# A change to a kernel

A Trainium2 kernel in raw Bass for eight cores. Each change is traced through the code before it is run; then its result is given, and at the end why.

## The inputs

From the reference program:

~~~python
kernel_name = 'mk_recurrent_d1_jaxref_1024_0d6967'
def setup_inputs(seed: int = 0):
    np.random.seed(seed)
    _w = jnp.asarray
    def _L0_attn_setup():
        import jax, jax.numpy as jnp
        import numpy as np
        import math
        D_MODEL = 1024
        N_HEADS = 16
        D_HEAD = D_MODEL // N_HEADS
        DECAY_MAX = 0.99
        LN_EPS = 1e-05
        def _decay_mask(S):
            i = jnp.arange(S, dtype=jnp.float32)[:, None]
            j = jnp.arange(S, dtype=jnp.float32)[None, :]
            diff = i - j
            return jnp.where(diff >= 0, jnp.power(jnp.float32(DECAY_MAX), diff), 0.0)
        key = jax.random.key(seed)
        ks = jax.random.split(key, 12)
        B, S = (2, 2048)
        x = jax.random.normal(ks[0], (B, S, D_MODEL), dtype=jnp.float32)
        def w(k):
            return jax.random.normal(k, (D_MODEL, D_MODEL), dtype=jnp.float32) * 0.02
        return {'x': x, 'Wq': w(ks[1]), 'bq': jnp.zeros((D_MODEL,), jnp.float32), 'Wk': w(ks[2]), 'bk': jnp.zeros((D_MODEL,), jnp.float32), 'Wv': w(ks[3]), 'bv': jnp.zeros((D_MODEL,), jnp.float32), 'Wg': w(ks[4]), 'bg': jnp.zeros((D_MODEL,), jnp.float32), 'Wo': w(ks[5]), 'bo': jnp.zeros((D_MODEL,), jnp.float32), 'gamma': jnp.ones((D_MODEL,), jnp.float32), 'beta': jnp.zeros((D_MODEL,), jnp.float32)}
    _L0_attn_in = _L0_attn_setup()
    def _L0_ffn_setup():
        import jax, jax.numpy as jnp
        import numpy as np
        N_EMBD = 1024
        N_STATE = 4096
        key = jax.random.key(seed)
        k_x, k_w1, k_b1, k_w2, k_b2 = jax.random.split(key, 5)
        x = jax.random.normal(k_x, (4, 2048, N_EMBD), dtype=jnp.float32)
        w1 = jax.random.normal(k_w1, (N_EMBD, N_STATE), dtype=jnp.float32) * (1.0 / np.sqrt(N_EMBD))
        b1 = jax.random.normal(k_b1, (N_STATE,), dtype=jnp.float32) * 0.02
        w2 = jax.random.normal(k_w2, (N_STATE, N_EMBD), dtype=jnp.float32) * (1.0 / np.sqrt(N_STATE))
        b2 = jax.random.normal(k_b2, (N_EMBD,), dtype=jnp.float32) * 0.02
        return {'x': x, 'w1': w1, 'b1': b1, 'w2': w2, 'b2': b2}
    _L0_ffn_in = _L0_ffn_setup()
    _d = {
        "L0_attn_x": _L0_attn_in["x"],
        "L0_attn_Wq": _L0_attn_in["Wq"],
        "L0_attn_bq": _L0_attn_in["bq"],
        "L0_attn_Wk": _L0_attn_in["Wk"],
        "L0_attn_bk": _L0_attn_in["bk"],
        "L0_attn_Wv": _L0_attn_in["Wv"],
        "L0_attn_bv": _L0_attn_in["bv"],
        "L0_attn_Wg": _L0_attn_in["Wg"],
        "L0_attn_bg": _L0_attn_in["bg"],
        "L0_attn_Wo": _L0_attn_in["Wo"],
        "L0_attn_bo": _L0_attn_in["bo"],
        "L0_attn_gamma": _L0_attn_in["gamma"],
        "L0_attn_beta": _L0_attn_in["beta"],
        "L0_ffn_w1": _L0_ffn_in["w1"],
        "L0_ffn_b1": _L0_ffn_in["b1"],
        "L0_ffn_w2": _L0_ffn_in["w2"],
        "L0_ffn_b2": _L0_ffn_in["b2"],
    }
    _x0 = _d["L0_attn_x"]
    _d["L0_attn_x"] = jax.random.normal(jax.random.fold_in(jax.random.key(seed), 1), (2, 8192, 1024), dtype=_x0.dtype)
    del _x0
    return _d
~~~

## The kernel

This version passes the check below. Parts that the changes do not touch are left out, as marked.

~~~python
import numpy as np
import ml_dtypes
from contextlib import ExitStack
import concourse.bass as bass
import concourse.mybir as mybir
from concourse.bass_utils import run_bass_kernel_spmd
F32 = mybir.dt.float32
BF16 = mybir.dt.bfloat16
I32 = mybir.dt.int32
AF = mybir.ActivationFunctionType
ALU = mybir.AluOpType
D = 0.99
SEG = 2048
PRE = 3072
CH = 128
NC = SEG // CH
NPT = PRE // 128
NPP = NPT // 2
NSL = 8
DM = 1024
NDM = DM // 128
NH, DH = 16, 64
NP = NH // 2
DFF = 4096
NDH = DFF // 128
EPS = 1e-5
MAGIC = 0x5f3759df
D128 = float(D ** 128)
NGF = 4
UN = [(q, 0, 512) for q in range(2 * NC - 1)] + [(2 * NC - 1, 0, 256), (2 * NC - 1, 256, 256)]
UG = [0, 8, 16, 24, 33]
C_SQ, C_SUM, C_KD, C_EPS, C_BQ, C_BK, C_B1, C_MH, C_TRI, C_ID = 0, 26, 27, 28, 29, 37, 45, 77, 78, 206
C_IS = C_ID + 64
NCC = C_IS + NPT + 2
def build_nc():
    nc = bass.Bass("TRN2", target_bir_lowering=False, dynamic_dma_scratch_size=8192)
    xseg = nc.dram_tensor("xseg", [128, NC * DM], F32, kind="ExternalInput")
    cxp = nc.dram_tensor("cxp", [128, NCC + NPT * DM], F32, kind="ExternalInput")
    xpre = cxp[:, NCC:NCC + NPT * DM]
    Wq = nc.dram_tensor("Wq", [128, NDM * DM], F32, kind="ExternalInput")
    Wk = nc.dram_tensor("Wk", [128, NDM * DM], F32, kind="ExternalInput")
    Wv = nc.dram_tensor("Wv", [128, NDM * DM], F32, kind="ExternalInput")
    Wg = nc.dram_tensor("Wg", [128, NDM * DM], F32, kind="ExternalInput")
    Wo = nc.dram_tensor("Wo", [128, NDM * DM], F32, kind="ExternalInput")
    w1 = nc.dram_tensor("w1", [128, NDH * DM], F32, kind="ExternalInput")
    w2 = nc.dram_tensor("w2", [128, NDH * DM], F32, kind="ExternalInput")
    bkv = nc.dram_tensor("bkv", [128, 2 * DM], F32, kind="ExternalInput")
    bgb = nc.dram_tensor("bgb", [128, 3 * DM], F32, kind="ExternalInput")
    bob = nc.dram_tensor("bob", [128, DM], F32, kind="ExternalInput")
    b2b = nc.dram_tensor("b2b", [128, DM], F32, kind="ExternalInput")
    out = nc.dram_tensor("out", [SEG, DM], F32, kind="ExternalOutput")
    s_scr = nc.dram_tensor("s_scr", [SEG, DM], F32, kind="Internal")
    w1b = nc.dram_tensor("w1b", [128, 24 * DM], BF16, kind="Internal")
    w2b = nc.dram_tensor("w2b", [128, NDH * DM], BF16, kind="Internal")
    st = ExitStack()
    def SB(name, shape, dtype):
        return st.enter_context(nc.sbuf_tensor(name, shape, dtype))
    def PS(name, n):
        return st.enter_context(nc.psum_tensor(name, [128, n], F32))
    def SEM(name):
        return st.enter_context(nc.semaphore(name))
    W3 = SB("W3", [128, 24576], BF16)
    WGO = SB("WGO", [128, 16384], BF16)
    W1A = SB("W1A", [128, 8192], BF16)
    xnT = SB("xnT", [128, 16384], BF16)
    AB = SB("AB", [128, 16384], BF16)
    CHB = SB("CHB", [128, 2 * NCC + 16384], BF16)
    cS = CHB[:, 0:2 * NCC].bitcast(F32)
    HB = CHB[:, 2 * NCC:2 * NCC + 16384]
    EB = SB("EB", [128, 5120], F32)
    cB = SB("cB", [128, NPT], BF16)
    mcol = SB("mcol", [128, NDM], F32)
    bnst = SB("bnst", [128, 120], F32)
    mv = SB("mv", [128, 20], F32)
    mvp = SB("mvp", [128, 2 * NPT + 4], F32)
    rs = SB("rs", [128, NPT + 2], F32)
    scA = SB("scA", [128, NPT + NC], F32)
    biA = SB("biA", [128, NPT + NC], F32)
    vE = SB("vE", [128, 10], F32)
    d_wm, d_zz = SEM("warm_ready"), SEM("zeros_ready")
    nY = SB("nY", [128, 10], F32)
    nT = SB("nT", [128, 10], F32)
    zz = SB("zz", [128, 512], BF16)
    warm = SB("warm", [128, 1], F32)
    ident = cS[:, C_ID:C_ID + 64].bitcast(BF16)
    tri4 = cS[:, C_TRI:C_TRI + 128].unsqueeze(1).broadcast_to([128, 4, 128])
    def Wv_(dm, c0, n): return W3[:, 1024 * dm + c0:1024 * dm + c0 + n]
    def Wk_(dm, c0, n): return W3[:, 8192 + 1024 * dm + c0:8192 + 1024 * dm + c0 + n]
    def Wq_(dm, c0, n): return W3[:, 16384 + 1024 * dm + c0:16384 + 1024 * dm + c0 + n]
    def Wg_(dm, c0, n): return WGO[:, 1024 * dm + c0:1024 * dm + c0 + n]
    def Wo_(dm, c0, n): return WGO[:, 8192 + 1024 * dm + c0:8192 + 1024 * dm + c0 + n]
    def XH(j, c0, n):
        if j < 8:
            return W3[:, 16384 + 1024 * j + c0:16384 + 1024 * j + c0 + n]
        return WGO[:, 1024 * (j - 8) + c0:1024 * (j - 8) + c0 + n]
    def MS(at, c0, n): return W1A[:, 1024 * at + c0:1024 * at + c0 + n]
    def w1_(k, dm):
        if k < 8:
            return W1A[:, 1024 * k + 128 * dm:1024 * k + 128 * dm + 128]
        return W3[:, 1024 * (k - 8) + 128 * dm:1024 * (k - 8) + 128 * dm + 128]
    def w2_(lt, c0, n):
        if lt < 16:
            return WGO[:, 1024 * lt + c0:1024 * lt + c0 + n]
        return AB[:, 1024 * (lt - 16) + c0:1024 * (lt - 16) + c0 + n]
    def xnT_(dm, t0, n):
        return xnT[:, 2048 * dm + t0:2048 * dm + t0 + n]
    xnT3 = xnT[:, :].rearrange("p (d n) -> p d n", n=2048)
    MS3 = W1A[:, :].rearrange("p (b n) -> p b n", n=1024)
# ... lines 109 to 116 left out
    GG = AB[:, 14336:16384].bitcast(F32)
    xg = [HB[:, 4096:6144].bitcast(F32), HB[:, 6144:8192].bitcast(F32)]
    bkd = HB[:, 8192:9216]
    bvB = HB[:, 9216:10240]
    bgS = HB[:, 10240:12288].bitcast(F32)
    gmS = HB[:, 12288:14336].bitcast(F32)
# ... lines 123 to 127 left out
    S = EB[:, 3072:3584]
# ... lines 129 to 136 left out
    TP = [AB[:, 10240 + 1024 * k:11264 + 1024 * k] for k in range(6)] + [
        EB[:, 0:512].bitcast(BF16), EB[:, 512:1024].bitcast(BF16)]
    zS = sstg[0]
    mB = As
    b2S = EB[:, 3072:4096]
    zF = [EB[:, 0:512], EB[:, 512:1024]]
# ... lines 143 to 149 left out
    bank = [ring[0][:, :], ring[1][:, :], ring[2][:, :], ring[3][:, :],
            psc[:, 0:512], psc[:, 512:1024], pR[:, 0:512], pR[:, 512:1024]]
    (U_K0, U_K1, U_G0, U_G1, U_V0, U_V1, U_Q0, U_AT, U_Q1, U_XT, U_KT, U_O0, U_O1) = range(13)
    def slot(i, u):
        return (13 * i + u) % 4
    def hslot(k):
        return (13 * NC + (k + 4 if k < 2 else k + 5 if k < 3 else k + 7 if k < 6
                           else k + 8 if k < 7 else k + 10)) % 4
    l_bkv, l_bg, l_bo = SEM("bkv_in"), SEM("bgb_in"), SEM("bo_in")
# ... lines 159 to 169 left out
    l_out = [SEM("out0_stored"), SEM("out1_stored")]
    p_m = SEM("m_summed")
    p_tr = SEM("m_transposed")
    p_z = SEM("z_summed")
# ... lines 174 to 184 left out
    d_cb = SEM("cb_ready")
    d_pe = SEM("dve_prefix_evicted")
    d_zs, d_tp = SEM("z_ready"), SEM("tp_evicted")
# ... lines 188 to 193 left out
    a_xh = SEM("prefix_tiles")
    a_pe = SEM("act_prefix_evicted")
# ... lines 196 to 201 left out
    g_ms, g_mb = SEM("zeroed"), SEM("mb_ready")
    g_gg, g_gb, g_s = SEM("gg_ready"), SEM("gb_ready"), SEM("s_ready")
    def sp_prog(e):
# ... lines 205 to 212 left out
        def x_chunk(c):
            e.dma_start(out=xg[c % 2], in_=xseg[:, 1024 * c:1024 * c + 1024]
                        ).then_inc(l_xs[c % 2], 16)
        e.wait_ge(a_xh, 4)
        x_chunk(0)
        x_chunk(1)
        e.wait_ge(a_xn, 1)
        x_chunk(2)
        for i in range(NC + 2):
# ... lines 222 to 224 left out
            if i == NC:
                e.wait_ge(p_q, 2 * NC)
                e.wait_ge(l_w1c, 16 * 6)
                e.dma_start(out=W3[:, :], in_=w1b[:, :]).then_inc(l_w1r, 16)
                e.wait_ge(p_g, 2 * NC)
                e.wait_ge(l_w2c, 16 * 8)
                e.dma_start(out=WGO[:, 0:8192], in_=w2b[:, 0:8192]).then_inc(l_w2g, 16)
            if i >= 2:
                o = i - 2
# ... lines 234 to 239 left out
        e.wait_ge(p_o, 2 * NC)
        e.dma_start(out=WGO[:, 8192:16384], in_=w2b[:, 8192:16384]).then_inc(l_w2o, 16)
        e.wait_ge(a_sb, 2 * NC)
        e.dma_start(out=b2S, in_=b2b[:, :]).then_inc(l_b2, 16)
        e.wait_ge(l_ss[0], 8 * NC)
        def again(q):
            n, c0 = q // 2, 512 * (q % 2)
            e.dma_start(out=xF[q % 2], in_=xseg[:, 1024 * n + c0:1024 * n + c0 + 512]
                        ).then_inc(l_x[q % 2], 16)
            e.dma_start(out=sF[q % 2], in_=s_scr[128 * n:128 * n + 128, c0:c0 + 512]
                        ).then_inc(l_s[q % 2], 16)
        again(0)
        again(1)
        for u, (q, b0, w) in enumerate(UN):
            n, c0 = q // 2, 512 * (q % 2) + b0
            e.wait_ge(d_o, u + 1)
            e.dma_start(out=out[128 * n:128 * n + 128, c0:c0 + w], in_=zF[q % 2][:, b0:b0 + w]
                        ).then_inc(l_out[q % 2], 16)
            if q + 2 < 2 * NC:
# ... lines 259 to 261 left out
    def pool_prog(e):
        e.wait_ge(l_xt1[0], 16)
        for j in range(NPT + 2):
            e.wait_ge(d_ve, j + 1)
            e.tensor_scalar(rs[:, j:j + 1], mvp[:, 2 * j + 1:2 * j + 2], EPS,
                            cS[:, C_IS + j:C_IS + j + 1], ALU.add, ALU.mult).then_inc(g_nw, 1)
            e.wait_ge(g_nw, 2 * j + 1)
            e.tensor_tensor(scA[:, j:j + 1], rs[:, j:j + 1], cS[:, C_MH:C_MH + 1],
                            ALU.pow).then_inc(g_nw, 1)
            e.wait_ge(g_nw, 2 * j + 2)
            e.tensor_scalar(biA[:, j:j + 1], mvp[:, 2 * j:2 * j + 1], -1.0, scA[:, j:j + 1],
                            ALU.mult, ALU.mult).then_inc(g_xs, 1)
            if j == NPT - 4:
                e.wait_ge(l_xp[-2], 16)
                e.dma_start(out=W3[:, 0:8192], in_=Wv[:, :]).then_inc(l_wv, 16)
            if j == NPT - 2:
                e.dma_start(out=HB[:, 8192:10240], in_=bkv[:, :]).then_inc(l_bkv, 16)
                e.dma_start(out=W3[:, 8192:16384], in_=Wk[:, :]).then_inc(l_wk, 16)
        e.wait_ge(d_pe, 2)
        e.tensor_copy(mB.rearrange("p (d n) -> p d n", n=128),
                      mcol[:, :].unsqueeze(2).broadcast_to([128, NDM, 128])).then_inc(g_mb, 1)
        e.wait_ge(g_mb, 1)
        e.memset(Sbd, 0.0).then_inc(g_ms, 1)
        e.wait_ge(g_ms, 1)
        e.memset(Kp4[0:64, :, 1, :], 0.0).then_inc(g_ms, 1)
        e.wait_ge(g_ms, 2)
        e.memset(Kp4[64:128, :, 0, :], 0.0).then_inc(g_ms, 1)
        e.wait_ge(p_m, 7)
        e.dma_start(out=W3[:, 16384:24576], in_=Wq[:, :]).then_inc(l_wq, 16)
        e.dma_start(out=WGO[:, 0:8192], in_=Wg[:, :]).then_inc(l_wg, 16)
        e.dma_start(out=HB[:, 10240:16384].bitcast(F32), in_=bgb[:, :]).then_inc(l_bg, 16)
        e.dma_start(out=WGO[:, 8192:16384], in_=Wo[:, :]).then_inc(l_wo, 16)
        e.dma_start(out=boS, in_=bob[:, :]).then_inc(l_bo, 16)
        e.wait_ge(p_tp, 8)
        e.dma_start(out=W1A[:, :], in_=w1[:, 0:8192]).then_inc(l_w1a, 16)
        e.wait_ge(l_bg, 16)
        e.wait_ge(g_ms, 3)
        for i in range(1, NC + 2):
            a, o = i - 1, i - 2
            if a < NC:
# ... lines 302 to 305 left out
                if o >= 1:
                    e.wait_ge(g_s, o)
                e.tensor_tensor(GG, Gb, gmS, ALU.mult).then_inc(g_gg, 1)
                e.wait_ge(g_gg, a + 1)
                e.tensor_tensor(Gb, Gb, btS, ALU.mult).then_inc(g_gb, 1)
            if 1 <= i <= 6:
                k = i - 1
# ... lines 313 to 318 left out
            if o >= 0:
                e.wait_ge(a_o, 2 * o + 2)
                e.wait_ge(g_gb, min(a + 1, NC))
                if o == 0:
                    e.wait_ge(l_bo, 16)
                e.tensor_tensor(sstg[o % 2], sstg[o % 2], boS, ALU.add).then_inc(g_s, 1)
    def dve_prog(v):
        nch = [0]
        def step(ins):
            nch[0] += 1
            ins.then_inc(d_ch, 1)
        def after_step():
            v.wait_ge(d_ch, nch[0])
        def bn(src, k):
            step(v.bn_stats(bnst[:, 12 * k:12 * k + 6], src[:, 0:512]))
            step(v.bn_stats(bnst[:, 12 * k + 6:12 * k + 12], src[:, 512:1024]))
            after_step()
            step(v.bn_aggr(mv[:, 2 * k:2 * k + 2], bnst[:, 12 * k:12 * k + 12]))
        def rsqrt(cs):
# ... lines 338 to 341 left out
            step(v.tensor_scalar(nY.bitcast(I32)[:, cs], nY.bitcast(I32)[:, cs], MAGIC + 1,
                                 None, ALU.add))
            for _ in range(2):
                after_step()
                step(v.tensor_tensor(nT[:, cs], nY[:, cs], nY[:, cs], ALU.mult))
                after_step()
                step(v.scalar_tensor_tensor(nT[:, cs], nT[:, cs], -0.5, vE[:, cs],
                                            ALU.mult, ALU.mult))
                after_step()
                step(v.scalar_tensor_tensor(nY[:, cs], nT[:, cs], 1.5, nY[:, cs],
                                            ALU.add, ALU.mult))
            after_step()
        v.memset(zz[:, :], 0.0).then_inc(d_zz, 1)
        v.memset(warm[:, :], 1.0).then_inc(d_wm, 1)
        for j in range(NPT + 2):
# ... lines 357 to 363 left out
                elif j % 2 == 0:
                    v.wait_ge(l_xp[(j - NSL) // 2], 16)
                src = xpb[j // 2][:, 1024 * (j % 2):1024 * (j % 2) + 1024]
            step(v.bn_stats(bnst[:, 12 * k:12 * k + 6], src[:, 0:512]))
            step(v.bn_stats(bnst[:, 12 * k + 6:12 * k + 12], src[:, 512:1024]))
            after_step()
            v.bn_aggr(mvp[:, 2 * j:2 * j + 2], bnst[:, 12 * k:12 * k + 12]).then_inc(d_ve, 1)
            if j == 0:
                v.wait_ge(l_xt1[0], 16)
                v.tensor_copy(cB[:, :], cS[:, C_SQ:C_SQ + NPT]).then_inc(d_cb, 1)
        v.wait_ge(p_m, 1)
        v.tensor_copy(MS(0, 0, 512), bank[0]).then_inc(d_pe, 1)
        v.wait_ge(p_m, 3)
        v.tensor_copy(mcol[:, :], bank[2][:, 448:456]).then_inc(d_pe, 1)
        v.tensor_copy(MS(1, 128, 448), bank[2][:, 0:448]).then_inc(d_pe, 1)
        v.wait_ge(p_m, 5)
        v.tensor_copy(MS(5, 640, 384), bank[7][:, 0:384]).then_inc(d_pe, 1)
        v.wait_ge(p_m, 6)
        v.tensor_copy(MS(2, 256, 384), bank[4][:, 0:384])
        v.tensor_copy(MS(6, 768, 128), bank[4][:, 384:512]).then_inc(d_pe, 1)
        v.wait_ge(p_m, 7)
        v.tensor_copy(MS(3, 384, 320), bank[0][:, 0:320]).then_inc(d_pe, 1)
        v.wait_ge(p_tr, 1)
        v.tensor_copy(MS3[:, 1:8, 0:128],
                      bank[6].bitcast(BF16)[:, 0:896].rearrange("p (b n) -> p b n", n=128)
                      ).then_inc(d_pe, 1)
        v.wait_ge(p_tr, 3)
        v.tensor_copy(MS3[:, 3:8, 256:384],
                      bank[2].bitcast(BF16)[:, 0:640].rearrange("p (b n) -> p b n", n=128)
                      ).then_inc(d_pe, 1)
        v.wait_ge(p_tr, 7)
        v.tensor_copy(MS3[:, 4:8, 384:512],
                      bank[4].bitcast(BF16)[:, 0:512].rearrange("p (b n) -> p b n", n=128)
                      ).then_inc(d_pe, 1)
        v.wait_ge(l_bkv, 16)
        v.tensor_scalar(bkd, bkd, cS[:, C_KD:C_KD + 1], None, ALU.mult).then_inc(d_bk, 1)
        for ns in range(2):
            v.wait_ge(p_z, ns + 1)
            v.scalar_tensor_tensor(zS[:, 512 * ns:512 * ns + 512], bvB[:, 512 * ns:512 * ns + 512],
                                   cS[:, C_SUM:C_SUM + 1], bank[ns], ALU.mult, ALU.add
                                   ).then_inc(d_zs, 1)
        for n in range(NDM):
            at = 7 - n
            v.wait_ge(p_tp, n + 1)
            v.scalar_tensor_tensor(TP[at], bvB, mcol[:, at:at + 1], [pR, psc][n % 2][:, :],
                                   ALU.mult, ALU.add).then_inc(d_tp, 1)
        v.wait_ge(d_zs, 2)
        for hh in range(2):
            r0 = 64 * hh
            step(v.tensor_tensor(
                S3[r0:r0 + 64], zS.rearrange("p (h n) -> p h n", n=128)[r0:r0 + 64, :, r0:r0 + 64],
                cS[r0:r0 + 64, C_BK:C_BK + NP].unsqueeze(2).broadcast_to([64, NP, 64]), ALU.mult))
        psc3 = psc[:, :].rearrange("p (h n) -> p h n", n=128)
        def K(c):
            for ns in range(2):
                v.wait_ge(p_k, 2 * c + ns + 1)
                if c == 0:
                    v.wait_ge(d_bk, 1)
                if c >= 2:
                    v.wait_ge(p_su, 2 * (c - 1))
                v.scalar_tensor_tensor(Kt[c % 2][:, 512 * ns:512 * ns + 512],
                                       ring[slot(c, U_K0 + ns)][:, :], cS[:, C_KD:C_KD + 1],
                                       bkd[:, 512 * ns:512 * ns + 512], ALU.mult, ALU.add
                                       ).then_inc(d_k, 1)
        def V(c, ns):
            v.wait_ge(p_v, 2 * c + ns + 1)
            if c >= 2:
                v.wait_ge(p_su, 2 * (c - 1))
            v.tensor_tensor(Vb[c % 2][:, 512 * ns:512 * ns + 512], ring[slot(c, U_V0 + ns)][:, :],
                            bvB[:, 512 * ns:512 * ns + 512], ALU.add).then_inc(d_v, 1)
        def G(c, ns):
            if ns == 0 and c >= 1:
                v.wait_ge(d_as, c)
            v.wait_ge(p_g, 2 * c + ns + 1)
            if c == 0:
                v.wait_ge(l_bg, 16)
            v.tensor_tensor(Gb[:, 512 * ns:512 * ns + 512], ring[slot(c + 1, U_G0 + ns)][:, :],
                            bgS[:, 512 * ns:512 * ns + 512], ALU.add).then_inc(d_g, 1)
        def mask(a, b):
            v.wait_ge(p_sc, 4 * a + b + 1)
            if 4 * a + b >= 2:
                v.wait_ge(p_pv, 4 * a + b - 1)
            v.tensor_tensor(Pb[b % 2].rearrange("p (h n) -> p h n", n=128),
                            psc[:, 512 * (b % 2):512 * (b % 2) + 512].rearrange(
                                "p (h n) -> p h n", n=128),
                            tri4, ALU.mult).then_inc(d_m, 1)
        def r_stats(a, ns):
            v.wait_ge(p_pv, 4 * a + 2 * ns + 2)
            step(v.bn_stats(bnst[:, 108 + 6 * ns:114 + 6 * ns], pR[:, 512 * ns:512 * ns + 512]))
        def x_stats(c):
            v.wait_ge(l_xs[c % 2], 16 * (c // 2 + 1))
            bn(xg[c % 2], 8)
            after_step()
            step(v.tensor_scalar(vE[:, 8:9], mv[:, 17:18], EPS, None, ALU.add))
        def x_scale(c):
            cs = slice(NPT + c, NPT + c + 1)
            step(v.tensor_copy(scA[:, cs], nY[:, 8:9]))
            v.scalar_tensor_tensor(biA[:, cs], mv[:, 16:17], -1.0, nY[:, 8:9],
                                   ALU.mult, ALU.mult).then_inc(d_ln, 1)
        def r_scale(k):
            after_step()
            step(v.bn_aggr(mv[:, 18:20], bnst[:, 108:120]))
            after_step()
            step(v.tensor_tensor(vE[:, 9:10], mv[:, 19:20], cS[:, C_EPS:C_EPS + 1], ALU.add))
            rsqrt(slice(k, 10))
        def state(a):
            for hh in range(2):
                r0 = 64 * hh
                v.wait_ge(p_su, 2 * a + 2)
                v.wait_ge(a_sb, 2 * a + 2)
                v.scalar_tensor_tensor(S3[r0:r0 + 64], S3[r0:r0 + 64], D128,
                                       psc3[r0:r0 + 64, :, r0:r0 + 64], ALU.mult, ALU.add
                                       ).then_inc(d_su, 1)
        def late(a):
            v.wait_ge(g_gg, a + 1)
            v.scalar_tensor_tensor(tS, pR[:, :], mv[:, 18:19], GG, ALU.subtract, ALU.mult
                                   ).then_inc(d_t, 1)
            v.wait_ge(d_t, a + 1)
            v.wait_ge(g_gb, a + 1)
            if a >= 1:
                v.wait_ge(p_at, a)
            v.scalar_tensor_tensor(As, tS, nY[:, 9:10], Gb, ALU.mult, ALU.add
                                   ).then_inc(d_as, 1)
        K(0)
        v.wait_ge(p_s0, 1)
        after_step()
        for hh in range(2):
            r0 = 64 * hh
            v.tensor_tensor(S3[r0:r0 + 64], S3[r0:r0 + 64], psc3[r0:r0 + 64, :, r0:r0 + 64],
                            ALU.add).then_inc(d_su, 1)
        V(0, 0)
        V(0, 1)
# ... lines 496 to 527 left out
        for u, (q, b0, w) in enumerate(UN):
# ... lines 529 to 531 left out
            if q >= 2:
                v.wait_ge(l_out[q % 2], 16 * (q // 2))
            v.tensor_tensor(z, bank[4 + u % 4][:, 0:w], b2S[:, c0:c0 + w], ALU.add).then_inc(d_z, 1)
            v.wait_ge(d_z, u + 1)
            v.wait_ge(l_s[q % 2], 16 * (q // 2 + 1))
            v.scalar_tensor_tensor(sq, z, 0.5, sq, ALU.mult, ALU.mult).then_inc(d_w, 1)
            v.wait_ge(d_w, u + 1)
            v.wait_ge(a_th, u + 1)
            v.scalar_tensor_tensor(th, th, 1.0, sq, ALU.add, ALU.mult).then_inc(d_u, 1)
            v.wait_ge(d_u, u + 1)
            v.wait_ge(l_x[q % 2], 16 * (q // 2 + 1))
            v.tensor_tensor(z, th, xq, ALU.add).then_inc(d_o, 1)
    def act_prog(a):
        def xnorm(c):
            if c < 2:
                a.wait_ge(g_xs, NPT + 2)
            else:
                a.wait_ge(d_ln, c - 1)
            if c >= 1:
                a.wait_ge(p_xt, c)
            a.activation(xnb, xg[c % 2], AF.Identity, bias=biA[:, NPT + c:NPT + c + 1],
                         scale=scA[:, NPT + c:NPT + c + 1]).then_inc(a_xn, 1)
        def xT(c):
            a.wait_ge(p_xt, c + 1)
            a.copy(xnT3[:, :, 128 * c:128 * c + 128],
                   ringb[slot(c - 1, U_XT)].rearrange("p (d n) -> p d n", n=128)
                   ).then_inc(a_xt, 1)
        def Q(c, half):
            a.wait_ge(p_q, 2 * c + half + 1)
            if c >= 2:
                a.wait_ge(p_pv, 4 * (c - 1))
            for f in range(4 * half, 4 * half + 4):
                k = a.activation(Qb[c % 2][:, 128 * f:128 * f + 128],
                                 ring[slot(c, [U_Q0, U_Q1][half])]
                                 [:, 128 * (f % 4):128 * (f % 4) + 128],
                                 AF.Identity, bias=cS[:, C_BQ + f:C_BQ + f + 1])
            k.then_inc(a_q, 1)
        def KT(c):
            a.wait_ge(p_kt, c + 1)
            if c == 0:
                a.wait_ge(g_ms, 3)
            else:
                a.wait_ge(p_sc, 4 * c)
            src = ringb[slot(c, U_KT if c else U_AT)].rearrange("p (h n) -> p h n", n=128)
            a.copy(Kp4[0:64, :, 0, :], src[0:64]).then_inc(a_kt, 1)
            a.copy(Kp4[64:128, :, 1, :], src[64:128]).then_inc(a_kt, 1)
        def sbd(c):
            a.wait_ge(d_su, 2 * c + 2)
            if c == 0:
                a.wait_ge(g_ms, 1)
            else:
                a.wait_ge(p_pv, 4 * c)
            for hh in range(2):
                r0 = 64 * hh
                a.activation(Sbd3[r0:r0 + 64, :, r0:r0 + 64], S3[r0:r0 + 64], AF.Copy,
                             scale=D128).then_inc(a_sb, 1)
        def sig(c):
            for ns in range(2):
                a.wait_ge(d_g, 2 * c + ns + 1)
                g = Gb[:, 512 * ns:512 * ns + 512]
                a.activation(g, g, AF.Sigmoid).then_inc(a_sig, 1)
        def asT(o, k):
            a.wait_ge(p_at, o + 1)
            if o >= 1:
                a.wait_ge(p_o, 2 * o)
            a.copy(AsT, ringb[k]).then_inc(a_at, 1)
        def O(o, ns, k):
            a.wait_ge(p_o, 2 * o + ns + 1)
            if o >= 2 and ns == 0:
                a.wait_ge(l_ss[o % 2], 16 * (o // 2))
            a.copy(sstg[o % 2][:, 512 * ns:512 * ns + 512], ring[k][:, :]).then_inc(a_o, 1)
        def gelu(g, lt):
            k = 32 * g + lt
            a.wait_ge(p_h, k + 1)
            if lt == 0 and g >= 1:
                a.wait_ge(p_y, 8 * g)
            if k == 8:
                a.wait_ge(d_g, 2 * NC)
                a.wait_ge(g_gb, NC)
            a.activation(HB[:, 512 * lt:512 * lt + 512], ring[hslot(k)][:, :], AF.Gelu,
                         bias=cS[:, C_B1 + lt:C_B1 + lt + 1]).then_inc(a_h, 1)
        a.wait_ge(d_wm, 1)
        a.activation(warm[:, :], warm[:, :], AF.Sigmoid)
        for j in range(NPT):
            a.wait_ge(g_xs, j + 1)
            a.activation(XH(j, 0, 1024),
                         xpb[j // 2][:, 1024 * (j % 2):1024 * (j % 2) + 1024],
                         AF.Identity, bias=biA[:, j:j + 1], scale=scA[:, j:j + 1]
                         ).then_inc(a_xh, 1)
        a.wait_ge(p_m, 1)
        a.copy(MS(0, 512, 512), bank[1]).then_inc(a_pe, 1)
        a.wait_ge(p_m, 2)
        a.copy(MS(1, 576, 448), bank[3][:, 0:448]).then_inc(a_pe, 1)
        a.wait_ge(p_m, 4)
        a.copy(MS(4, 512, 512), bank[6]).then_inc(a_pe, 1)
        a.wait_ge(d_pe, 4)
        a.copy(MS(7, 896, 128), bank[7][:, 384:512]).then_inc(a_pe, 1)
        a.wait_ge(p_m, 6)
        a.copy(MS(2, 640, 384), bank[5][:, 0:384]).then_inc(a_pe, 1)
        a.copy(MS(6, 896, 128), bank[5][:, 384:512]).then_inc(a_pe, 1)
        a.wait_ge(p_m, 7)
        a.copy(MS(3, 704, 320), bank[1][:, 0:320]).then_inc(a_pe, 1)
        a.wait_ge(p_tr, 2)
        a.copy(MS3[:, 2:8, 128:256],
               bank[7].bitcast(BF16)[:, 0:768].rearrange("p (b n) -> p b n", n=128)
               ).then_inc(a_pe, 1)
        a.wait_ge(p_tr, 6)
        a.copy(MS3[:, 5:8, 512:640],
               bank[3].bitcast(BF16)[:, 0:384].rearrange("p (b n) -> p b n", n=128)
               ).then_inc(a_pe, 1)
        a.copy(MS3[:, 6:8, 640:768],
               bank[3].bitcast(BF16)[:, 384:640].rearrange("p (b n) -> p b n", n=128))
        a.copy(MS(7, 768, 128), bank[3].bitcast(BF16)[:, 640:768]).then_inc(a_pe, 1)
        xnorm(0)
        xT(0)
        xnorm(1)
        KT(0)
        Q(0, 0)
        xT(1)
        Q(0, 1)
        sbd(0)
        for i in range(1, NC):
# ... lines 654 to 699 left out
    def pe_prog(t):
        def mm(o, l, r, start, stop):
            return t.matmul(o, l, r, start=start, stop=stop, skip_group_check=True)
        t.wait_ge(d_zz, 1)
        for k in range(20):
            mm(bank[0], zz[:, 0:128], zz[:, :], True, True)
        t.wait_ge(d_cb, 1)
        for j in range(NPT):
            t.wait_ge(a_xh, j + 1)
            s0, s1 = j == 0, j == NPT - 1
            mm(bank[0], XH(j, 0, 128), XH(j, 0, 512), s0, s1)
            m0 = mm(bank[1], XH(j, 0, 128), XH(j, 512, 512), s0, s1)
            mm(bank[2][:, 0:448], XH(j, 128, 128), XH(j, 128, 448), s0, s1)
            m1 = mm(bank[3][:, 0:448], XH(j, 128, 128), XH(j, 576, 448), s0, s1)
            for at in range(NDM):
                mc = mm(bank[2][:, 448 + at:449 + at], XH(j, 128 * at, 128), cB[:, j:j + 1],
                        False, s1)
            m4 = mm(bank[6], XH(j, 512, 128), XH(j, 512, 512), s0, s1)
            mm(bank[7][:, 0:384], XH(j, 640, 128), XH(j, 640, 384), s0, s1)
            m7 = mm(bank[7][:, 384:512], XH(j, 896, 128), XH(j, 896, 128), False, s1)
            mm(bank[4][:, 0:384], XH(j, 256, 128), XH(j, 256, 384), s0, s1)
            mm(bank[5][:, 0:384], XH(j, 256, 128), XH(j, 640, 384), s0, s1)
            mm(bank[4][:, 384:512], XH(j, 768, 128), XH(j, 768, 128), False, s1)
            m2 = mm(bank[5][:, 384:512], XH(j, 768, 128), XH(j, 896, 128), False, s1)
            if s1:
                for k in (m0, m1, mc, m4, m7, m2):
                    k.then_inc(p_m, 1)
        def turn(at, bk, k0):
            for k, bt in enumerate(range(at + 1, NDM)):
                i = t.transpose(bank[bk].bitcast(BF16)[:, 128 * (k0 + k):128 * (k0 + k) + 128],
                                MS(at, 128 * bt, 128), ident)
            i.then_inc(p_tr, 1)
        t.wait_ge(d_pe, 1)
        t.wait_ge(a_pe, 1)
        for j in range(NPT):
            mm(bank[0][:, 0:320], XH(j, 384, 128), XH(j, 384, 320), j == 0, j == NPT - 1)
            i = mm(bank[1][:, 0:320], XH(j, 384, 128), XH(j, 704, 320), j == 0, j == NPT - 1)
        i.then_inc(p_m, 1)
        t.wait_ge(d_pe, 4)
        t.wait_ge(a_pe, 5)
        turn(0, 6, 0)
        turn(1, 7, 0)
        t.wait_ge(d_pe, 5)
        t.wait_ge(a_pe, 6)
        turn(2, 2, 0)
        turn(4, 3, 0)
        turn(5, 3, 3)
        turn(6, 3, 5)
        t.wait_ge(g_mb, 1)
        t.wait_ge(l_wv, 16)
        t.wait_ge(d_pe, 6)
        t.wait_ge(a_pe, 7)
        turn(3, 4, 0)
        for ns in range(2):
            for at in range(NDM):
                i = mm(bank[ns], mB[:, 128 * at:128 * at + 128], Wv_(at, 512 * ns, 512),
                       at == 0, at == NDM - 1)
            i.then_inc(p_z, 1)
        def xT(c):
            t.wait_ge(a_xn, c + 1)
            if c == 0:
                t.wait_ge(d_zs, 2)
            else:
                t.wait_ge(d_v, 2 * c)
            k = ringb[slot(c - 1, U_XT)]
            for dm in range(NDM):
                i = t.transpose(k[:, 128 * dm:128 * dm + 128], xnb[:, 128 * dm:128 * dm + 128],
                                ident)
            i.then_inc(p_xt, 1)
        for n in range(NDM):
            at = 7 - n
            if n == 0:
                t.wait_ge(d_pe, 7)
                t.wait_ge(a_pe, 8)
            if n == 1:
                t.wait_ge(d_pe, 9)
                t.wait_ge(a_pe, 10)
            if n >= 2:
                t.wait_ge(d_tp, n - 1)
            for bt in range(NDM):
                for ns in range(2):
                    i = mm([pR, psc][n % 2][:, 512 * ns:512 * ns + 512],
                           MS(bt, 128 * at, 128), Wv_(bt, 512 * ns, 512),
                           bt == 0, bt == NDM - 1)
            i.then_inc(p_tp, 1)
            if n == 4:
                xT(0)
        def K(c):
            t.wait_ge(a_xt, c + 1)
            for ns in range(2):
                if c == 0:
                    t.wait_ge(l_wk, 16)
                elif c == 1 and ns == 1:
                    t.wait_ge(a_q, 1)
                elif ns == 1:
                    t.wait_ge(a_kt, 2 * c)
                for dm in range(NDM):
                    i = mm(ring[slot(c, U_K0 + ns)][:, :], xnT_(dm, 128 * c, 128),
                           Wk_(dm, 512 * ns, 512), dm == 0, dm == NDM - 1)
                i.then_inc(p_k, 1)
        def V(c, ns):
            t.wait_ge(d_k, 2 * c + ns + 1)
            for dm in range(NDM):
                i = mm(ring[slot(c, U_V0 + ns)][:, :], xnT_(dm, 128 * c, 128),
                       Wv_(dm, 512 * ns, 512), dm == 0, dm == NDM - 1)
            i.then_inc(p_v, 1)
        def Q(c, half):
# ... lines 807 to 812 left out
            for f in range(4 * half, 4 * half + 4):
                for dm in range(NDM):
                    i = mm(ring[slot(c, [U_Q0, U_Q1][half])]
                           [:, 128 * (f % 4):128 * (f % 4) + 128],
                           Wq_(dm, 128 * f, 128), xnT_(dm, 128 * c, 128), dm == 0, dm == NDM - 1)
            i.then_inc(p_q, 1)
        def G(c, ns):
            for dm in range(NDM):
                i = mm(ring[slot(c + 1, U_G0 + ns)][:, :], xnT_(dm, 128 * c, 128),
                       Wg_(dm, 512 * ns, 512), dm == 0, dm == NDM - 1)
            i.then_inc(p_g, 1)
        def KT(c):
            t.wait_ge(d_k, 2 * c + 2)
            if c >= 1:
                t.wait_ge(a_q, 2 * c + 1)
            k = ringb[slot(c, U_KT if c else U_AT)]
            for hp in range(NP):
                i = t.transpose(k[:, 128 * hp:128 * hp + 128],
                                Kt[c % 2][:, 128 * hp:128 * hp + 128], ident)
            i.then_inc(p_kt, 1)
        def scores(a, b):
            if b == 0:
                t.wait_ge(a_q, 2 * a + 2)
                t.wait_ge(a_kt, 2 * a + 2)
                t.wait_ge(d_su, 2 * a + 2)
            elif b >= 2:
                t.wait_ge(d_m, 4 * a + b - 1)
            for h in range(4 * b, 4 * b + 4):
                c0 = 512 * (b % 2) + 128 * (h % 4)
                i = mm(psc[:, c0:c0 + 128], Kpad[:, 128 * h:128 * h + 128],
                       Qb[a % 2][:, 128 * (h // 2):128 * (h // 2) + 128], True, True)
            i.then_inc(p_sc, 1)
        def retained(a, b):
# ... lines 846 to 850 left out
            for hp in (2 * b, 2 * b + 1):
                mm(pR[:, 128 * hp:128 * hp + 128], Qb[a % 2][:, 128 * hp:128 * hp + 128],
                   Sbd[:, 128 * hp:128 * hp + 128], hp % 4 == 0, False)
            t.wait_ge(d_m, 4 * a + b + 1)
            for h in range(4 * b, 4 * b + 4):
                i = mm(pR[:, 64 * h:64 * h + 64], Pb[b % 2][:, 128 * (h % 4):128 * (h % 4) + 128],
                       Vb[a % 2][:, 64 * h:64 * h + 64], False, True)
            i.then_inc(p_pv, 1)
        def su(a):
            t.wait_ge(d_m, 4 * a + 4)
            for hp in range(NP):
                i = mm(psc[:, 128 * hp:128 * hp + 128], Kt[a % 2][:, 128 * hp:128 * hp + 128],
                       Vb[a % 2][:, 128 * hp:128 * hp + 128], True, True)
                if hp % 4 == 3:
                    i.then_inc(p_su, 1)
        def asT(o, k):
            t.wait_ge(d_as, o + 1)
            for dm in range(NDM):
                i = t.transpose(ringb[k][:, 128 * dm:128 * dm + 128],
                                As[:, 128 * dm:128 * dm + 128], ident)
            i.then_inc(p_at, 1)
        def O(o, ns, k):
            t.wait_ge(a_at, o + 1)
            if o == 0:
                t.wait_ge(l_wo, 16)
            for dm in range(NDM):
                i = mm(ring[k][:, :], AsT[:, 128 * dm:128 * dm + 128], Wo_(dm, 512 * ns, 512),
                       dm == 0, dm == NDM - 1)
            i.then_inc(p_o, 1)
        t.wait_ge(d_zs, 2)
        K(0)
        t.wait_ge(d_tp, 8)
# ... lines 883 to 934 left out
        def H(g, lt):
            for dm in range(NDM):
                i = mm(ring[hslot(32 * g + lt)][:, :], w1_(lt, dm), xnT_(dm, 512 * g, 512),
                       dm == 0, dm == NDM - 1)
            i.then_inc(p_h, 1)
# ... lines 940 to 1022 left out
def _pm(a, nt, n):
    return np.ascontiguousarray(
        np.asarray(a, np.float32).reshape(nt, 128, n)
        .transpose(1, 0, 2).reshape(128, nt * n))
def _host_consts():
    j = np.arange(128, dtype=np.float64)
    kd = D ** (128 - j)
    tri = (np.arange(128)[None, :] >= np.arange(128)[:, None]).astype(np.float32)
    ident = np.eye(128, dtype=ml_dtypes.bfloat16).view(np.float32)
    return kd[:, None], EPS * 64.0 * kd[:, None] ** 2, tri, ident
def shared_inputs(inputs):
    f32 = np.float32
    def rows(*vs):
        v = np.concatenate([np.asarray(v, f32).reshape(-1) for v in vs])
        return np.ascontiguousarray(np.broadcast_to(v[None, :], (128, v.size)))
# ... lines 1038 to 1050 left out
def core_inputs(inputs, core, shared=None):
# ... lines 1052 to 1064 left out
    def colT(v, nt):
        return np.asarray(v, f32).reshape(nt, 128).T
# ... lines 1067 to 1075 left out
    m.update(xseg=_pm(xseg, NC, DM),
             cxp=np.ascontiguousarray(np.concatenate([cst, _pm(xpre, NPT, DM)], axis=1), dtype=f32))
    return m
def kernel(**inputs):
    shared = shared_inputs(inputs)
    in_maps = [core_inputs(inputs, core, shared) for core in range(8)]
    nc = build_nc()
    res = run_bass_kernel_spmd(nc, in_maps, core_ids=list(range(8)))
    shards = [res.results[i]["out"] for i in range(8)]
    full = np.concatenate(shards, axis=0).reshape(2, 8192, 1024)
    return np.ascontiguousarray(full.astype(np.float32))
# ... lines 1087 to 1103 left out
~~~

## The check

Each version is built for the chip and then run in the instruction-level simulator with its race detector on. The run must end, and the outputs must be finite and agree with the reference within bounds. A version can fail by a data race, a semaphore race, a deadlock, NaN or inf, wrong values, a read of memory that it has not written, or a refusal by the build. The simulator fills memory that was never written with NaN and refuses most reads of bytes that still belong to an earlier tile. The race detector takes semaphore waits and drains, with what follows from them, as order. Queue order serves between TensorE's matmuls and transposes, except in the row-tile case below; on another engine it does not order a compute instruction's write after an earlier compute instruction's read, whatever the distance. It also counts as data races, when nothing orders them, two engines on one PSUM bank and 32-partition quadrant, reads included; two matmuls from different row tiles of one tiling mode into one bank and quadrant; and two Pool instructions in which different Q7 cores both read or both write the same 16 partitions, the cores being counted from each operand's start partition. A wait on an engine's compute instruction covers its earlier compute instructions. Most reads of SBUF or PSUM bytes last written under another tensor's name are refused, padding included.

## Change 1, to the kernel above

~~~diff
--- before.py
+++ after.py
@@ -59,8 +59,10 @@
         return st.enter_context(nc.psum_tensor(name, [128, n], F32))
     def SEM(name):
         return st.enter_context(nc.semaphore(name))
-    W3 = SB("W3", [128, 24576], BF16)
-    WGO = SB("WGO", [128, 16384], BF16)
+    WW = SB("WW", [128, 41056], BF16)
+    W3 = WW[:, 0:24576]
+    WGO = WW[:, 24576:40960]
+    WXH = WW[:, 16384:16384 + 1028 * NPT].rearrange("p (j n) -> p j n", n=1028)
     W1A = SB("W1A", [128, 8192], BF16)
     xnT = SB("xnT", [128, 16384], BF16)
     AB = SB("AB", [128, 16384], BF16)
@@ -68,7 +70,6 @@
     cS = CHB[:, 0:2 * NCC].bitcast(F32)
     HB = CHB[:, 2 * NCC:2 * NCC + 16384]
     EB = SB("EB", [128, 5120], F32)
-    cB = SB("cB", [128, NPT], BF16)
     mcol = SB("mcol", [128, NDM], F32)
     bnst = SB("bnst", [128, 120], F32)
     mv = SB("mv", [128, 20], F32)
@@ -90,9 +91,7 @@
     def Wg_(dm, c0, n): return WGO[:, 1024 * dm + c0:1024 * dm + c0 + n]
     def Wo_(dm, c0, n): return WGO[:, 8192 + 1024 * dm + c0:8192 + 1024 * dm + c0 + n]
     def XH(j, c0, n):
-        if j < 8:
-            return W3[:, 16384 + 1024 * j + c0:16384 + 1024 * j + c0 + n]
-        return WGO[:, 1024 * (j - 8) + c0:1024 * (j - 8) + c0 + n]
+        return WW[:, 16384 + 1028 * j + c0:16384 + 1028 * j + c0 + n]
     def MS(at, c0, n): return W1A[:, 1024 * at + c0:1024 * at + c0 + n]
     def w1_(k, dm):
         if k < 8:
@@ -277,16 +276,18 @@
             if j == NPT - 2:
                 e.dma_start(out=HB[:, 8192:10240], in_=bkv[:, :]).then_inc(l_bkv, 16)
                 e.dma_start(out=W3[:, 8192:16384], in_=Wk[:, :]).then_inc(l_wk, 16)
-        e.wait_ge(d_pe, 2)
-        e.tensor_copy(mB.rearrange("p (d n) -> p d n", n=128),
-                      mcol[:, :].unsqueeze(2).broadcast_to([128, NDM, 128])).then_inc(g_mb, 1)
-        e.wait_ge(g_mb, 1)
+        e.wait_ge(a_xh, 16)
         e.memset(Sbd, 0.0).then_inc(g_ms, 1)
         e.wait_ge(g_ms, 1)
         e.memset(Kp4[0:64, :, 1, :], 0.0).then_inc(g_ms, 1)
         e.wait_ge(g_ms, 2)
         e.memset(Kp4[64:128, :, 0, :], 0.0).then_inc(g_ms, 1)
-        e.wait_ge(p_m, 7)
+        e.wait_ge(g_ms, 3)
+        e.wait_ge(p_m, 8)
+        e.wait_ge(d_pe, 4)
+        e.wait_ge(a_pe, 6)
+        e.tensor_copy(mB.rearrange("p (d n) -> p d n", n=128),
+                      mcol[:, :].unsqueeze(2).broadcast_to([128, NDM, 128])).then_inc(g_mb, 1)
         e.dma_start(out=W3[:, 16384:24576], in_=Wq[:, :]).then_inc(l_wq, 16)
         e.dma_start(out=WGO[:, 0:8192], in_=Wg[:, :]).then_inc(l_wg, 16)
         e.dma_start(out=HB[:, 10240:16384].bitcast(F32), in_=bgb[:, :]).then_inc(l_bg, 16)
@@ -370,18 +371,22 @@
             v.bn_aggr(mvp[:, 2 * j:2 * j + 2], bnst[:, 12 * k:12 * k + 12]).then_inc(d_ve, 1)
             if j == 0:
                 v.wait_ge(l_xt1[0], 16)
-                v.tensor_copy(cB[:, :], cS[:, C_SQ:C_SQ + NPT]).then_inc(d_cb, 1)
+                v.tensor_copy(WXH[:, :, 1024:1025], cS[:, C_SQ:C_SQ + NPT].unsqueeze(2)
+                              ).then_inc(d_cb, 1)
         v.wait_ge(p_m, 1)
         v.tensor_copy(MS(0, 0, 512), bank[0]).then_inc(d_pe, 1)
-        v.wait_ge(p_m, 3)
-        v.tensor_copy(mcol[:, :], bank[2][:, 448:456]).then_inc(d_pe, 1)
-        v.tensor_copy(MS(1, 128, 448), bank[2][:, 0:448]).then_inc(d_pe, 1)
+        v.wait_ge(p_m, 2)
+        v.tensor_copy(MS(1, 128, 448), bank[2][:, 0:448])
+        v.tensor_copy(MS(4, 512, 64), bank[2][:, 448:512]).then_inc(d_pe, 1)
         v.wait_ge(p_m, 5)
-        v.tensor_copy(MS(5, 640, 384), bank[7][:, 0:384]).then_inc(d_pe, 1)
+        v.tensor_copy(MS(5, 640, 384), bank[6][:, 0:384])
+        v.tensor_copy(mcol[:, 5:6], bank[6][:, 384:385])
+        v.tensor_copy(MS(6, 768, 126), bank[6][:, 385:511]).then_inc(d_pe, 1)
         v.wait_ge(p_m, 6)
-        v.tensor_copy(MS(2, 256, 384), bank[4][:, 0:384])
-        v.tensor_copy(MS(6, 768, 128), bank[4][:, 384:512]).then_inc(d_pe, 1)
-        v.wait_ge(p_m, 7)
+        v.tensor_copy(MS(2, 256, 380), bank[4][:, 0:380])
+        v.tensor_copy(MS(6, 894, 130), bank[4][:, 380:510])
+        v.tensor_copy(mcol[:, 6:7], bank[4][:, 510:511]).then_inc(d_pe, 1)
+        v.wait_ge(p_m, 8)
         v.tensor_copy(MS(3, 384, 320), bank[0][:, 0:320]).then_inc(d_pe, 1)
         v.wait_ge(p_tr, 1)
         v.tensor_copy(MS3[:, 1:8, 0:128],
@@ -397,16 +402,18 @@
                       ).then_inc(d_pe, 1)
         v.wait_ge(l_bkv, 16)
         v.tensor_scalar(bkd, bkd, cS[:, C_KD:C_KD + 1], None, ALU.mult).then_inc(d_bk, 1)
-        for ns in range(2):
-            v.wait_ge(p_z, ns + 1)
-            v.scalar_tensor_tensor(zS[:, 512 * ns:512 * ns + 512], bvB[:, 512 * ns:512 * ns + 512],
-                                   cS[:, C_SUM:C_SUM + 1], bank[ns], ALU.mult, ALU.add
-                                   ).then_inc(d_zs, 1)
+        v.wait_ge(a_pe, 6)
         for n in range(NDM):
             at = 7 - n
             v.wait_ge(p_tp, n + 1)
             v.scalar_tensor_tensor(TP[at], bvB, mcol[:, at:at + 1], [pR, psc][n % 2][:, :],
                                    ALU.mult, ALU.add).then_inc(d_tp, 1)
+            if n == 1:
+                for ns in range(2):
+                    v.wait_ge(p_z, ns + 1)
+                    v.scalar_tensor_tensor(
+                        zS[:, 512 * ns:512 * ns + 512], bvB[:, 512 * ns:512 * ns + 512],
+                        cS[:, C_SUM:C_SUM + 1], bank[ns], ALU.mult, ALU.add).then_inc(d_zs, 1)
         v.wait_ge(d_zs, 2)
         for hh in range(2):
             r0 = 64 * hh
@@ -620,28 +627,33 @@
                          ).then_inc(a_xh, 1)
         a.wait_ge(p_m, 1)
         a.copy(MS(0, 512, 512), bank[1]).then_inc(a_pe, 1)
-        a.wait_ge(p_m, 2)
+        a.wait_ge(p_m, 3)
+        a.copy(mcol[:, 1:2], bank[3][:, 448:449])
+        a.copy(mcol[:, 0:1], bank[3][:, 449:450])
         a.copy(MS(1, 576, 448), bank[3][:, 0:448]).then_inc(a_pe, 1)
         a.wait_ge(p_m, 4)
-        a.copy(MS(4, 512, 512), bank[6]).then_inc(a_pe, 1)
-        a.wait_ge(d_pe, 4)
-        a.copy(MS(7, 896, 128), bank[7][:, 384:512]).then_inc(a_pe, 1)
-        a.wait_ge(p_m, 6)
-        a.copy(MS(2, 640, 384), bank[5][:, 0:384]).then_inc(a_pe, 1)
-        a.copy(MS(6, 896, 128), bank[5][:, 384:512]).then_inc(a_pe, 1)
+        a.copy(mcol[:, 4:5], bank[7][:, 448:449])
+        a.copy(MS(4, 576, 448), bank[7][:, 0:448]).then_inc(a_pe, 1)
         a.wait_ge(p_m, 7)
+        a.copy(mcol[:, 2:3], bank[5][:, 388:389])
+        a.copy(MS(2, 636, 388), bank[5][:, 0:388]).then_inc(a_pe, 1)
+        a.wait_ge(p_m, 8)
         a.copy(MS(3, 704, 320), bank[1][:, 0:320]).then_inc(a_pe, 1)
+        a.copy(mcol[:, 3:4], bank[1][:, 320:321])
+        a.copy(mcol[:, 7:8], bank[1][:, 449:450])
+        a.copy(MS(7, 896, 128), bank[1][:, 321:449]).then_inc(a_pe, 1)
         a.wait_ge(p_tr, 2)
         a.copy(MS3[:, 2:8, 128:256],
                bank[7].bitcast(BF16)[:, 0:768].rearrange("p (b n) -> p b n", n=128)
                ).then_inc(a_pe, 1)
         a.wait_ge(p_tr, 6)
+        a.copy(MS(7, 768, 128), bank[3].bitcast(BF16)[:, 640:768])
         a.copy(MS3[:, 5:8, 512:640],
                bank[3].bitcast(BF16)[:, 0:384].rearrange("p (b n) -> p b n", n=128)
                ).then_inc(a_pe, 1)
         a.copy(MS3[:, 6:8, 640:768],
-               bank[3].bitcast(BF16)[:, 384:640].rearrange("p (b n) -> p b n", n=128))
-        a.copy(MS(7, 768, 128), bank[3].bitcast(BF16)[:, 640:768]).then_inc(a_pe, 1)
+               bank[3].bitcast(BF16)[:, 384:640].rearrange("p (b n) -> p b n", n=128)
+               ).then_inc(a_pe, 1)
         xnorm(0)
         xT(0)
         xnorm(1)
@@ -708,21 +720,19 @@
             t.wait_ge(a_xh, j + 1)
             s0, s1 = j == 0, j == NPT - 1
             mm(bank[0], XH(j, 0, 128), XH(j, 0, 512), s0, s1)
-            m0 = mm(bank[1], XH(j, 0, 128), XH(j, 512, 512), s0, s1)
+            k1 = mm(bank[1], XH(j, 0, 128), XH(j, 512, 512), s0, s1)
             mm(bank[2][:, 0:448], XH(j, 128, 128), XH(j, 128, 448), s0, s1)
-            m1 = mm(bank[3][:, 0:448], XH(j, 128, 128), XH(j, 576, 448), s0, s1)
-            for at in range(NDM):
-                mc = mm(bank[2][:, 448 + at:449 + at], XH(j, 128 * at, 128), cB[:, j:j + 1],
-                        False, s1)
-            m4 = mm(bank[6], XH(j, 512, 128), XH(j, 512, 512), s0, s1)
-            mm(bank[7][:, 0:384], XH(j, 640, 128), XH(j, 640, 384), s0, s1)
-            m7 = mm(bank[7][:, 384:512], XH(j, 896, 128), XH(j, 896, 128), False, s1)
-            mm(bank[4][:, 0:384], XH(j, 256, 128), XH(j, 256, 384), s0, s1)
-            mm(bank[5][:, 0:384], XH(j, 256, 128), XH(j, 640, 384), s0, s1)
-            mm(bank[4][:, 384:512], XH(j, 768, 128), XH(j, 768, 128), False, s1)
-            m2 = mm(bank[5][:, 384:512], XH(j, 768, 128), XH(j, 896, 128), False, s1)
+            k2 = mm(bank[2][:, 448:512], XH(j, 512, 128), XH(j, 512, 64), False, s1)
+            mm(bank[3][:, 0:449], XH(j, 128, 128), XH(j, 576, 449), s0, s1)
+            k3 = mm(bank[3][:, 449:450], XH(j, 0, 128), XH(j, 1024, 1), False, s1)
+            k4 = mm(bank[7][:, 0:449], XH(j, 512, 128), XH(j, 576, 449), s0, s1)
+            mm(bank[6][:, 0:385], XH(j, 640, 128), XH(j, 640, 385), s0, s1)
+            k5 = mm(bank[6][:, 385:511], XH(j, 768, 128), XH(j, 768, 126), False, s1)
+            mm(bank[4][:, 0:380], XH(j, 256, 128), XH(j, 256, 380), s0, s1)
+            k6 = mm(bank[4][:, 380:511], XH(j, 768, 128), XH(j, 894, 131), False, s1)
+            k7 = mm(bank[5][:, 0:389], XH(j, 256, 128), XH(j, 636, 389), s0, s1)
             if s1:
-                for k in (m0, m1, mc, m4, m7, m2):
+                for k in (k1, k2, k3, k4, k5, k6, k7):
                     k.then_inc(p_m, 1)
         def turn(at, bk, k0):
             for k, bt in enumerate(range(at + 1, NDM)):
@@ -732,29 +742,30 @@
         t.wait_ge(d_pe, 1)
         t.wait_ge(a_pe, 1)
         for j in range(NPT):
-            mm(bank[0][:, 0:320], XH(j, 384, 128), XH(j, 384, 320), j == 0, j == NPT - 1)
-            i = mm(bank[1][:, 0:320], XH(j, 384, 128), XH(j, 704, 320), j == 0, j == NPT - 1)
+            s0, s1 = j == 0, j == NPT - 1
+            mm(bank[0][:, 0:320], XH(j, 384, 128), XH(j, 384, 320), s0, s1)
+            mm(bank[1][:, 0:321], XH(j, 384, 128), XH(j, 704, 321), s0, s1)
+            i = mm(bank[1][:, 321:450], XH(j, 896, 128), XH(j, 896, 129), False, s1)
         i.then_inc(p_m, 1)
         t.wait_ge(d_pe, 4)
-        t.wait_ge(a_pe, 5)
+        t.wait_ge(a_pe, 4)
         turn(0, 6, 0)
         turn(1, 7, 0)
-        t.wait_ge(d_pe, 5)
-        t.wait_ge(a_pe, 6)
         turn(2, 2, 0)
         turn(4, 3, 0)
         turn(5, 3, 3)
         turn(6, 3, 5)
-        t.wait_ge(g_mb, 1)
         t.wait_ge(l_wv, 16)
-        t.wait_ge(d_pe, 6)
-        t.wait_ge(a_pe, 7)
+        t.wait_ge(d_pe, 5)
+        t.wait_ge(a_pe, 6)
         turn(3, 4, 0)
-        for ns in range(2):
-            for at in range(NDM):
-                i = mm(bank[ns], mB[:, 128 * at:128 * at + 128], Wv_(at, 512 * ns, 512),
-                       at == 0, at == NDM - 1)
-            i.then_inc(p_z, 1)
+        def z():
+            t.wait_ge(g_mb, 1)
+            for ns in range(2):
+                for at in range(NDM):
+                    i = mm(bank[ns], mB[:, 128 * at:128 * at + 128], Wv_(at, 512 * ns, 512),
+                           at == 0, at == NDM - 1)
+                i.then_inc(p_z, 1)
         def xT(c):
             t.wait_ge(a_xn, c + 1)
             if c == 0:
@@ -769,11 +780,11 @@
         for n in range(NDM):
             at = 7 - n
             if n == 0:
-                t.wait_ge(d_pe, 7)
+                t.wait_ge(d_pe, 6)
                 t.wait_ge(a_pe, 8)
             if n == 1:
-                t.wait_ge(d_pe, 9)
-                t.wait_ge(a_pe, 10)
+                t.wait_ge(d_pe, 8)
+                t.wait_ge(a_pe, 9)
             if n >= 2:
                 t.wait_ge(d_tp, n - 1)
             for bt in range(NDM):
@@ -782,6 +793,8 @@
                            MS(bt, 128 * at, 128), Wv_(bt, 512 * ns, 512),
                            bt == 0, bt == NDM - 1)
             i.then_inc(p_tp, 1)
+            if n == 1:
+                z()
             if n == 4:
                 xT(0)
         def K(c):
~~~

### Trace

1. Inventory, in diff order.
 - `WW` [128, 41056] replaces tensors `W3` and `WGO`, which become views. `WXH` is a view with pitch 1028.
 - `cB` is removed, and `XH` moves to pitch 1028.
 - Pool: the memsets now start at `a_xh` 16. `mB` moves after `p_m` 8, `d_pe` 4 and `a_pe` 6, and the Wq DMA follows it.
 - DVE: the weight column goes to `WXH[:, :, 1024:1025]`. Evictions of banks 0, 2, 4 and 6 are re-cut, `mcol` is filled in pieces, and zS moves after n = 1.
 - ACT: evictions of banks 1, 3, 5 and 7 are re-cut, with `mcol` columns 0-4 and 7 apart from DVE's 5 and 6.
 - PE: the Gram groups carry a 1025th column, `p_m` now reaches 8, waits are renumbered, and `z()` runs after n = 1.

2. Space. 16384 + 1028·24 = 41056 columns, 82112 bytes. The other large tensors are W1A 16384, xnT 32768, AB 32768, CHB 2·(592+16384) = 33952 and EB 20480. The sum is 218464. The small printed tensors, rounded up to 32 bytes, are 32+480+96+224+128+160+160+64·3+1024+32 = 2528, giving 220992. From 229376, less the scratch of 8192, 221184 remain. It fits, for the printed allocations. Some lines among the views are left out.

3. Does the pitch put a tile over live data? Tile 0 starts at 16384 and tile 23 ends at 16384+23·1028+1024 = 41052. The old tiles filled 16384 to 40960, so only 96 columns at the end are new. `Wv` fills 0:8192 and `Wk` 8192:16384, both below. The weight column of tile j is 16384+1028j+1024, outside every ACT write of `XH(j, 0, 1024)`. DVE writes all 24 at j = 0, however, while old tiles there were written later. An input buffer hidden in that range would matter, but `xpb` is defined in left-out lines. Columns 1025-1027 are never read, since the longest slices end at 1024 (576+449, 640+385, 894+131, 636+389, 704+321, 896+129).

4. Is the strided copy legal? Output [128, 24, 1] has element step 1028; the input `unsqueeze(2)` has the same shape, float32 to BF16 on DVE in SBUF. PE waits `d_cb` 1 before any tile, and each `a_xh`. So every moving column is written before it is read, under the name `WW`.

5. Columns against evictions.
 - Bank 2: 0:448 is block 1 from 128; 448:512 is block 4, 512:576, copied to `MS(4, 512, 64)`.
 - Bank 3: 0:448 is block 1 from 576, 448 is mcol 1, 449 is mcol 0.
 - Bank 7: 0:448 is block 4 from 576, 448 is mcol 4.
 - Bank 6: 0:384 is block 5, 384 is mcol 5, 385:511 is block 6, 768:894.
 - Bank 4: 0:380 is block 2, 256:636; 380:510 is block 6, 894:1024; 510 is mcol 6.
 - Bank 5: 0:388 is block 2 from 636, 388 is mcol 2.
 - Bank 1, second pass: 0:320 is block 3 from 704, 320 is mcol 3, 321:449 is block 7, 449 is mcol 7.
 All eight columns and all upper blocks are present, each destination once.

6. Accumulation bits. At j = 0 the first matmul of each bank has start True; the second has False on disjoint columns, as in 385:511 after 0:385. The Trainium skill says a start clears bits over the whole bank and a later write onto clear bits overwrites. At j = 1..23 everything adds. The second pass restarts bank 1 at its j = 0 before 321:450. The sums are right.

7. `p_m`: k1..k7 are issued in the order k1, k2, k3, k4, k5, k6, k7 and finish banks 1, 2, 3, 7, 6, 4, 5; bank 0 precedes k1. DVE waits 1, 2, 5, 6, 8 for banks 0, 2, 6, 4, 0. ACT waits 1, 3, 4, 7, 8 for banks 1, 3, 7, 5, 1. Every wait matches its bank, and no bank has both readers at once.

8. `d_pe`: MS0 1, bank 2 2, bank 6 3, bank 4 4, MS3 5, then turns 6, 7, 8. `a_pe`: 1, 2, 3, 4, MS3 5, MS7 6, turn one 7, then 8, 9. Does PE reuse a bank early? The second pass waits 1/1. Turns 0, 1, 2 and 4-6 wait `d_pe` 4 and `a_pe` 4, covering banks 6, 7, 2, 3 and sources MS0, MS1, MS2, MS4, MS5, MS6. MS2 itself has no increment but precedes increment 4 on DVE. Turn 3 writes bank 4 after 5/6, which also covers MS3. Those waits free banks 0 and 1 for `z()`.

9. Are the mirrored blocks ready for the products? n = 0 reads column block 7, needing originals only; it waits `d_pe` 6 for bank 6 and `a_pe` 8 for bank 7. n = 1 reads `MS(7, 768, 128)`, now copied before increment 8, and waits 8/9. Bank 4, read last by DVE at increment 8, is free for psc. Later n need 512:768 from ACT, covered by 9, and the DVE mirrors, covered by 8.

10. `mcol` ordering. Pool waits `d_pe` 4 (columns 5, 6) and `a_pe` 6 (0-4, 7). DVE waits `a_pe` 6 before using `mcol[:, at:at + 1]`; its own two columns come back through PE, which waited on `d_pe` before `p_tp` 1. That is a semaphore chain, so the stale-scalar hazard is avoided.

11. Can the moved z deadlock? PE finishes n = 1, waits `g_mb`, raises `p_z`, then n = 2 needs `d_tp` 1. DVE gives `d_tp` 1 and 2, then takes `p_z` 1, 2. Pool needs only `p_m` 8, `d_pe` 4, `a_pe` 6 and earlier items. `xT(0)`, at n = 4, uses slot (-13+9) % 4 = 0, bank 0, after `d_zs` 2. No cycle results.

12. Does later z disturb buffers? TP[7] and TP[6], EB 0:1024, may now be written before PE reads `mB`. `As` is defined out of sight, so their separation cannot be shown. zS outlives all TP writes in the old order too, so it is disjoint from them.

13. Removed waits. Wq, Wg and Wo overwrite tiles after `p_m` 8, which follows the last matmul of both passes; the DVE column write is ordered by `d_cb` through PE. The memsets formerly stood behind `d_pe` 2, meaning all 24 tiles; `a_xh` 16 covers ACT's reads of tiles 0-15 only, and DVE's statistics reads are covered by `d_ve`. If `Sbd` or `Kp4` lies on a later input tile this races; their places are left out. `a_xh` 4 before the `xg` loads shows the same per-tile style of wait.

14. Weighing. Every printed count, column and bank closes. The riskiest new access is the memset after `a_xh` 16, with the placement of `As` next; neither is shown to conflict. The column write, the other novelty, is closed by `t.wait_ge(d_cb, 1)`. The forecast is a pass.

Verdict before the run: it passes the check (chance of passing: 81 in 100).

### Result

The version passed the check. It also gave the right result on a Trainium2 chip.

## Why change 1 passed

A near version failed with a data race:

~~~text
RaceCondition: Serialization hazard (Pool instruction with Q7 core 0 writing SBUF partitions 64-79 then Pool instruction with Q7 core 4 writing SBUF partitions 64-79): the earlier instruction is Pool instruction #88 and engine Pool is only synchronized with Pool instructions through #87 when the current instruction issues; two Q7 cores both reading, or both writing, the same 16 SBUF partitions at the same time can corrupt data and hang the Pool engine (seen on trn2 hardware). Make the Pool engine wait for the earlier instruction's completion before it issues the current one.
Earlier instruction:
[cut]
~~~

From that version to this one:

~~~diff
--- before.py
+++ after.py
@@ -283,4 +283,5 @@
         e.wait_ge(g_ms, 2)
         e.memset(Kp4[64:128, :, 0, :], 0.0).then_inc(g_ms, 1)
+        e.wait_ge(g_ms, 3)
         e.wait_ge(p_m, 8)
         e.wait_ge(d_pe, 4)
~~~

The place most easily broken is the new position of the `mB` copy on Pool. It used to run before the three memsets; now it directly follows `e.memset(Kp4[64:128, :, 0, :], 0.0).then_inc(g_ms, 1)`. That memset starts at partition 64, so, counting Q7 cores from the operand's start, core 0 writes partitions 64-79. The `mB` copy covers all 128 partitions from 0, so its core 4 writes the same 64-79.

The near version lacks only `e.wait_ge(g_ms, 3)`. Its other waits (`p_m`, `d_pe`, `a_pe`) say nothing about that memset, and Pool stood synchronized only through #87 when the later instruction issued. The message gives exactly this pair of cores and partitions; it prints only the number #88, and the code settles the rest. `e.wait_ge(g_ms, 2)` synchronizes Pool through the second memset, so #88 is the last one, and the `mB` copy is the only Pool compute instruction between it and the `e.wait_ge(g_ms, 3)` that already stood before the chunk loop. The rule comes from the message and the check's text: two cores writing one 16-partition group need a completion wait. With the wait, the increment of the last memset must have arrived before the copy issues.

Before the change, `e.wait_ge(g_mb, 1)`, `e.wait_ge(g_ms, 1)` and `e.wait_ge(g_ms, 2)` separated each of these Pool instructions from the next, and no compute instruction followed the last memset directly.

The trace in hindsight. The forecast was right, but the trace missed the riskiest spot. No step examines the neighbours of the moved `mB` copy on Pool or mentions `e.wait_ge(g_ms, 3)`; steps 1, 10 and 11 name only its waits on other engines.

Step 9 is right about bank 4 but incomplete: psc is banks 4 and 5 (`psc[:, 0:512], psc[:, 512:1024]`), and bank 5 is freed by ACT's `a_pe` 4, already covered. It also leaves out ACT's mirror 128:256, which `a_pe` 7 gives and the wait for 9 covers.

Step 1 is false in that the evictions of bank 0 are re-cut: both copies keep their columns, and only the second one's wait changes, from `p_m` 7 to 8. Step 8 is false in "MS2 itself has no increment" for ACT's part: `a.copy(MS(2, 636, 388), bank[5][:, 0:388])` raises `a_pe` to 4. Only DVE's part has none, and PE's waits cover both.

Step 14 calls the memset after `a_xh` 16 the riskiest new access; the near version shows that the `mB` copy behind the last memset was the place that failed, and the trace had not tested the Pool core overlap there.

Steps 3, 12 and 13 rest on left-out places of `xpb`, `As`, `Sbd` and `Kp4`; the pass settles those doubts for the simulator, and the chip run gave the right result.

To carry over. When a Pool instruction is moved behind another whose operand starts at a different partition, recount the Q7 cores from each start and look for a wait on the earlier one's completion.
